# A change to a kernel

A Trainium2 kernel in Tile. Each change is traced through the code before it is run; then its result is given, and at the end why.

## The inputs

From the reference program:

~~~python
kernel_name = 'mk_sandwich_d2_jaxref_r8_2c8213'
~~~

The reference program's inputs, by name, type and shape:

~~~text
L0_attn_x: float32 [1, 1024, 256]
L0_attn_w_qkv: float32 [6144, 256]
L0_attn_w_out: float32 [256, 2048]
L0_ffn_W_up: float32 [1024, 256]
L0_ffn_W_gate: float32 [1024, 256]
L0_ffn_W_down: float32 [256, 1024]
L1_attn_Wdq: float32 [64, 256]
L1_attn_Wuq: float32 [256, 64]
L1_attn_Wdkv: float32 [64, 256]
L1_attn_Wuk: float32 [256, 64]
L1_attn_Wuv: float32 [256, 64]
L1_attn_Wo: float32 [256, 256]
L1_ffn_lut: float32 [16]
L1_ffn_gate_idx: int32 [688, 256]
L1_ffn_up_idx: int32 [688, 256]
L1_ffn_down_idx: int32 [256, 688]
~~~

## The kernel

This version passes the check below.

~~~python
import math
from contextlib import ExitStack
import concourse.bass as bass
import concourse.tile as tile
from concourse import mybir
from concourse.masks import make_causal_mask, make_identity
from concourse._compat import with_exitstack
F16 = mybir.dt.float16
BF16 = mybir.dt.bfloat16
F32 = mybir.dt.float32
I32 = mybir.dt.int32
AF = mybir.ActivationFunctionType
ALU = mybir.AluOpType
AX = mybir.AxisListType
PSUM = bass.MemoryType.PSUM
P = 128
T = 1024
NT = T // P
C = 256
H = 16
HD = 128
E0 = 1024
E1 = 688
EPS = 1e-5
XS = 16.0
WS = 256.0
QS = 8.0
QEV = QS / (XS * WS)
OWS = 1024.0
ASC = QS * OWS
LNP = 12.0 * math.log(2.0)
MSC = 1.0 / (QS * QS * 4.0)
ESC = 1.0 / (QS * QS * math.sqrt(HD))
VMS = 1024.0
G1S = 1024.0
H1S = 2.0 ** -20
D1S = 1024.0
QT = 2
GROUPS = [((h, h + 1), ((0, 4), (4, 8))) for h in range(0, 12, 2)]
GROUPS += [((12, 13, 14, 15), ((0, 2), (2, 4), (4, 6), (6, 8)))]
DB = 2
DM = 2
LEAD = 3
PRATE = 1.2
KB = 5
VB = 3
OTB = 4
PTB = 3
GB = 3
MTB = 3
AP32, APH, QP32, QPH = 3, 4, 2, 3
SLOT = 3.8
PREP0 = 60.0
PSTEP = 1.0
RATE = 1.0
HI_MOD, HI_DVE = 2, 1
POST = ((0, 2), (2, 4), (4, 6), (6, 8))
TAGS = (("m", "p"), ("m", "p"), ("m", "p"), ("m", "p", "o"))
SLOTB = 5.0
LOP = 0.75
L0ONLY = False
@with_exitstack
def sandwich(ctx, tc, x, wqk, wv, wo, wu, wg, wd, wdc, wuq, wuqn, wdqn, wukn, wuvn, wot,
             lut, eidx, sgn, out):
    nc = tc.nc
    pool = lambda c, name, bufs, **k: c.enter_context(tc.tile_pool(name=name, bufs=bufs, **k))
    cp = pool(ctx, "const", 1)
    ps = pool(ctx, "ps", 1, space=PSUM)
    wp = pool(ctx, "work", 2)
    pw = pool(ctx, "weights", 1)
    kp = pool(ctx, "kv", 1)
    proj = ExitStack()
    ap = pool(proj, "proj", 1)
    qp = None
    def bank(tag, name):
        return ps.tile([P, 512], F32, tag=tag, name=name)
    def split(hi, lo, src, scale):
        nc.scalar.activation(hi, src, AF.Copy, scale=scale)
        nc.vector.scalar_tensor_tensor(lo, src, scale, hi, ALU.mult, ALU.subtract)
    def mm(dst, pairs, start=True, stop=True):
        n = len(pairs)
        for k, (l, r) in enumerate(pairs):
            nc.tensor.matmul(dst, l, r, start=start and k == 0, stop=stop and k == n - 1)
    def ln_stats(srcs, name):
        n = len(srcs)
        mv = wp.tile([P, n, 2], F32, tag="mv", name=f"mv_{name}")
        for i, s in enumerate(srcs):
            st = wp.tile([P, 6], F32, tag="bst", bufs=4, name=f"st_{name}_{i}")
            nc.vector.bn_stats(st, s)
            nc.vector.bn_aggr(mv[:, i, :], st)
        v = wp.tile([P, n], F32, tag="lnv", name=f"v_{name}")
        nc.vector.tensor_scalar(v, mv[:, :, 1], EPS, None, ALU.add)
        y = wp.tile([P, n], F32, tag="lny", name=f"y_{name}")
        nc.vector.tensor_scalar(y.bitcast(I32), v.bitcast(I32), -0.5, float(0x5F3759DF), ALU.mult, ALU.add)
        t = wp.tile([P, n], F32, tag="lnt", name=f"t_{name}")
        for _ in range(3):
            nc.vector.tensor_tensor(t, y, y, ALU.mult)
            nc.vector.scalar_tensor_tensor(t, t, -0.5, v, ALU.mult, ALU.mult)
            nc.vector.scalar_tensor_tensor(y, t, 1.5, y, ALU.add, ALU.mult)
        m = wp.tile([P, n], F32, tag="lnm", name=f"m_{name}")
        nc.vector.scalar_tensor_tensor(m, mv[:, :, 0], -1.0, y, ALU.mult, ALU.mult)
        return y, m
    def ln_apply(dst, src, y, m, i, eng):
        eng.tensor_scalar(dst, src, y[:, i:i + 1], m[:, i:i + 1], ALU.mult, ALU.add)
    def norm_T(src, n, name, tag, hi=None, lo=None, full=None):
        y, m = ln_stats([src[:, i, :] for i in range(n)], name)
        xn = wp.tile([P, n, C], F32, tag="xn", bufs=1, name=f"xn_{name}")
        for i in range(n):
            ln_apply(xn[:, i, :], src[:, i, :], y, m, i, nc.gpsimd if i % 2 else nc.vector)
        pt = bank(tag, f"xt_{name}")
        for ct in range(2):
            for i in range(n):
                nc.tensor.transpose(pt[:, (ct * n + i) * P:(ct * n + i + 1) * P], xn[:, i, ct * P:(ct + 1) * P], ident)
        pv = pt[:, :2 * n * P].rearrange("p (c t) -> p c t", c=2)
        if full is not None:
            nc.scalar.copy(full, pv)
        else:
            split(hi, lo, pv, XS)
    def residual(xc, src, n, name):
        y, m = ln_stats([src(i) for i in range(n)], name)
        for i in range(n):
            r = wp.tile([P, C], F32, tag="res", bufs=1, name=f"r_{name}_{i}")
            ln_apply(r, src(i), y, m, i, nc.gpsimd)
            nc.gpsimd.tensor_tensor(xc[:, i, :], xc[:, i, :], r, ALU.add)
    def softmax_tile(s, n, w, hw, scale, sums, name, hi_dve):
        nb = wp.tile([P, n], F32, tag="nb", bufs=4, name=f"nb{name}")
        if n == 1:
            sv = s[:, :w]
        else:
            sv = s[:, :n * hw].rearrange("p (n k) -> p n k", n=n)[:, :, :w]
        nc.vector.tensor_reduce(nb, sv, AX.X, ALU.max, negate=True)
        nc.vector.tensor_scalar(nb, nb, scale, LNP, ALU.mult, ALU.add)
        rp, pb, hb = (ap, AP32, APH) if qp is None else (qp, QP32, QPH)
        p32 = rp.tile([P, n * w], F32, tag="p32", bufs=pb, name=f"p{name}")
        for u in range(n):
            nc.scalar.activation(p32[:, u * w:(u + 1) * w], s[:, u * hw:u * hw + w], AF.Exp,
                                 bias=nb[:, u:u + 1], scale=scale, accum_out=sums[u])
        ph = rp.tile([P, 2, n * w], F16, tag="phl", bufs=hb, name=f"ph{name}")
        if hi_dve:
            nc.vector.tensor_copy(ph[:, 0, :], p32)
        else:
            nc.scalar.copy(ph[:, 0, :], p32)
        c = n * w if qp is None else int(n * w * LOP) // 64 * 64
        nc.gpsimd.tensor_tensor(ph[:, 1, :c], p32[:, :c], ph[:, 0, :c], ALU.subtract)
        if c < n * w:
            nc.vector.tensor_tensor(ph[:, 1, c:], p32[:, c:], ph[:, 0, c:], ALU.subtract)
        return ph.rearrange("p a k -> p (a k)")
    ident = cp.tile([P, P], F32, name="ident")
    make_identity(nc, ident)
    acc = cp.tile([P, NT, C], F32, name="acc")
    xTh = ap.tile([P, 2, T], F16, name="xTh")
    xTl = ap.tile([P, 2, T], F16, name="xTl")
    for t0 in range(0, NT, 2):
        xc = ap.tile([P, 2, C], F32, tag="lf", bufs=2, name=f"xi{t0}")
        for i in range(2):
            (nc.sync, nc.scalar)[i].dma_start(out=xc[:, i, :], in_=x[(t0 + i) * P:(t0 + i + 1) * P, :])
        sl = slice(t0 * P, (t0 + 2) * P)
        norm_T(xc, 2, f"l0{t0}", "mp"[t0 // 2 % 2], xTh[:, :, sl], xTl[:, :, sl])
    wsp, kts, qts, vts, ots, wos, raws = {}, {}, {}, {}, {}, {}, {}
    pairs, sums, pos, rbs = {}, {}, {}, {}
    def w_load(kind, a):
        if kind in "qk":
            t = ap.tile([P, 2, P], F32, tag="wqkr", bufs=2, name=f"wr{kind}{a}")
            nc.sync.dma_start(out=t, in_=wqk[a[0], :, "qk".index(kind)])
        else:
            t = ap.tile([P, 2, C], F32, tag="wraw", bufs=1, name=f"wr{kind}{a}")
            nc.sync.dma_start(out=t, in_=(wv if kind == "v" else wo)[a[0]])
        raws[kind, a] = t
    def w_split(kind, a):
        if kind in "qk":
            t = ap.tile([P, 2, 2, P], F16, tag="wqks", bufs=2, name=f"ws{kind}{a}")
        elif kind == "v":
            t = ap.tile([P, 2, 2, C], F16, tag="wvs", name=f"ws{kind}{a}")
        else:
            t = kp.tile([P, 2, 2, C], F16, tag="wos", bufs=2, name=f"ws{kind}{a}")
        split(t[:, 0], t[:, 1], raws.pop((kind, a)), OWS if kind == "o" else WS)
        wsp[kind, a] = t
    def qk_piece(kind, a, store, n, d0, c0, w):
        key = a if kind == "q" else a[0]
        if key not in store:
            store[key] = (ap if kind == "q" else kp).tile([P, 2, n], F16, tag=kind, bufs=KB if kind == "k" else 2,
                                                          name=f"{kind}{a}")
        dst, ws = store[key], wsp[kind, a]
        pq = bank("p", f"p{kind}{a}_{d0}")
        mm(pq[:, :w], [(ws[:, i, ct, :], b[:, ct, c0:c0 + w])
                       for i, b in ((0, xTh), (0, xTl), (1, xTh)) for ct in range(2)])
        split(dst[:, 0, d0:d0 + w], dst[:, 1, d0:d0 + w], pq[:, :w], QEV)
        if kind == "q" and a[0] in LATE:
            nc.sync.dma_start(out=qd[a[0] - LATE[0], :, :, c0:c0 + w], in_=dst[:, :, d0:d0 + w])
    def q_load(h, t0, nt):
        qts[h, t0, 1] = kp.tile([P, 2, nt * P], F16, tag="qb", bufs=3, name=f"ql{h}_{t0}")
        nc.sync.dma_start(out=qts[h, t0, 1], in_=qd[h - LATE[0], :, :, t0 * P:(t0 + nt) * P])
    def v_piece(g, i):
        if g not in vts:
            vts[g] = kp.tile([P, 2, NT, C], F16, tag="v", bufs=VB, name=f"v{g}")
        ws, vt = wsp["v", (g,)], vts[g]
        pv = bank("p", f"pv{g}_{i}")
        for j in range(2):
            mm(pv[:, j * C:(j + 1) * C], [(b[:, ct, (i + j) * P:(i + j + 1) * P], ws[:, a, ct, :])
                                          for a, b in ((0, xTh), (1, xTh), (0, xTl)) for ct in range(2)])
        pvv = pv.rearrange("p (i c) -> p i c", i=2)
        split(vt[:, 0, i:i + 2, :], vt[:, 1, i:i + 2, :], pvv, QEV)
    def stage_a(h, t0, i, pk, pi, pn):
        nm = f"{h}_{i}"
        if pi == 0:
            pairs[pk] = wp.tile([P, 2 * NT, pn * P], F16, tag="pT", bufs=PTB, name=f"pT{nm}")
            sums[pk] = wp.tile([P, pn], F32, tag="sm", bufs=6, name=f"sm{nm}")
        pT, sm, qt, kt = pairs[pk], sums[pk], qts[(h, t0, 1) if h in LATE else (h, t0)], kts[h]
        qs = slice((i - t0) * P, (i - t0 + 1) * P)
        s = ps.tile([P, T], F32, tag="s", bufs=2, name=f"s{nm}")
        for a, b in ((0, 0), (0, 1), (1, 0)):
            for j in range(2):
                js = slice(j * 512, (j + 1) * 512)
                nc.tensor.matmul(s[:, js], qt[:, a, qs], kt[:, b, js],
                                 start=(a == 0 and b == 0), stop=(a == 1))
        ph = softmax_tile(s, 1, T, T, ESC, [sm[:, pi:pi + 1]], nm, False)
        nc.sync.dma_start_transpose(out=pT[:, :, pi * P:(pi + 1) * P], in_=ph)
    def stage_b0(pk, n):
        ri = wp.tile([P, n], F32, tag="ri", bufs=3, name=f"ri{pk}")
        nc.vector.reciprocal(ri, sums.pop(pk))
        pr = bank("p", f"pr{pk}")
        for i in range(n):
            nc.tensor.transpose(pr[:, i * P:(i + 1) * P], ri[:, i:i + 1].to_broadcast([P, P]), ident)
        rbs[pk] = wp.tile([P, n * P], F32, tag="rb", name=f"rb{pk}")
        nc.scalar.copy(rbs[pk], pr[:, :n * P])
    def stage_b1(h, pk, n, part):
        if part == 0:
            pos[pk] = bank("o", f"po{pk}")
        vt, pT, po = vts[h // 2], pairs[pk], pos[pk]
        hc = (h % 2) * HD
        kbs = range(part * NT // n, (part + 1) * NT // n)
        mm(po[:, :n * P], [(vt[:, a, kb, hc:hc + HD], pT[:, b * NT + kb, :])
                           for kb in kbs for a, b in ((0, 0), (0, 1), (1, 0))], part == 0, part == n - 1)
    def stage_b2(h, t0, i0, pk, n, nt):
        if i0 == t0:
            ots[h, t0] = kp.tile([P, 2, nt * P], F16, tag="ot", bufs=OTB, name=f"ot{h}_{t0}")
        ot = ots[h, t0]
        o32 = wp.tile([P, n * P], F32, tag="o32", name=f"o32{pk}")
        nc.vector.tensor_tensor(o32, pos.pop(pk)[:, :n * P], rbs.pop(pk), ALU.mult)
        os_ = slice((i0 - t0) * P, (i0 - t0 + n) * P)
        nc.scalar.copy(ot[:, 0, os_], o32)
        nc.gpsimd.tensor_tensor(ot[:, 1, os_], o32, ot[:, 0, os_], ALU.subtract)
    def out_proj(heads, t0, t1, i, first):
        n = min(2, t1 - i)
        pa = bank("m", f"pa{heads[0]}_{i}")
        for u in range(n):
            qs = slice((i + u - t0) * P, (i + u - t0 + 1) * P)
            mm(pa[:, u * C:(u + 1) * C], [(ots[h, t0][:, a, qs], wsp["o", (h // 2,)][:, b, h % 2, :])
                                          for h in heads for a, b in ((0, 0), (0, 1), (1, 0))])
        dst = acc[:, i:i + n, :].rearrange("p u c -> p (u c)")
        if first:
            nc.scalar.activation(dst, pa[:, :n * C], AF.Copy, scale=1.0 / ASC)
        else:
            nc.vector.scalar_tensor_tensor(dst, pa[:, :n * C], 1.0 / ASC, dst, ALU.mult, ALU.add)
    mk = mv_ = None
    prep_done = []
    ev = []
    chunk_at = {}
    def at(slot, f, *a):
        ev.append((slot, len(ev), f, a))
    LATE = GROUPS[-1][0]
    dp = pool(ctx, "dram", 1, space=bass.MemoryType.DRAM)
    qd = dp.tile([len(LATE), P, 2, T], F16, name="qd")
    need = []
    u = pk = 0
    for gi, (heads, chunks) in enumerate(GROUPS):
        if gi < len(GROUPS) - 1:
            order = [(h, c, [c] if h == heads[-1] else []) for h in heads for c in chunks]
        else:
            order = [(h, c, [c] if h == heads[-1] else []) for c in chunks for h in heads]
        for h, (t0, t1), done in order:
            nt = t1 - t0
            if True:
                if t0 == 0:
                    if h % 2 == 0:
                        need += [(u + DB + 1, v_piece, "v", (h // 2,), (h // 2, i)) for i in range(0, NT, 2)]
                    need += [(u, qk_piece, "k", (h,), ("k", (h,), kts, T, j, j, 512)) for j in (0, 512)]
                if h not in LATE:
                    need.append((u, qk_piece, "q", (h, t0), ("q", (h, t0), qts, nt * P, 0, t0 * P, nt * P)))
                else:
                    if t0 == 0:
                        need += [(u - 2, qk_piece, "q", (h, j), ("q", (h, j), qts, 512, 0, j * P, 512)) for j in (0, 4)]
                    at(u - 2.5, q_load, h, t0, nt)
                for i0 in range(t0, t1, QT):
                    n = min(QT, t1 - i0)
                    for pi in range(n):
                        at(u + pi, stage_a, h, t0, i0 + pi, pk, pi, n)
                        at(u + n + DB + pi + 0.4, stage_b1, h, pk, n, pi)
                    at(u + n + DB + 0.3, stage_b0, pk, n)
                    at(u + n + DB + n - 0.2, stage_b2, h, t0, i0, pk, n, nt)
                    pk += 1
                    u += n
            for k, i in enumerate(range(t0, t1, 2) if done else ()):
                for hs in [heads[j:j + 4] for j in range(0, len(heads), 4)]:
                    at(u + DB + 3 + k + 0.6, out_proj, hs, t0, t1, i, gi == 0)
            chunk_at[t0] = u + DB + 5
    last = 1e9
    wfirst = {}
    for d, f, kind, key, a in sorted(need, key=lambda t: -t[0]):
        last = min(d - LEAD, last - 1.0 / PRATE)
        at(last, f, *a)
        wfirst[kind, key] = last
    for (kind, key), sl in list(wfirst.items()):
        if kind == "v":
            wfirst["o", key] = sl + 10
    for (kind, key), sl in wfirst.items():
        at(sl - 4, w_load, kind, key)
        at(sl - 1.5, w_split, kind, key)
    proj_end = max(e[0] for e in ev if e[2] in (qk_piece, v_piece, w_split))
    ub = 12 * NT
    def clock(slot):
        return slot * SLOT + max(0, slot - ub) * (SLOTB - SLOT)
    def l0_stream():
        nonlocal qp, mk, mv_
        t = -1e9
        for slot, _, f, a in sorted(ev, key=lambda e: e[:2]):
            if clock(slot) > t:
                t = clock(slot)
                yield t
            if slot > proj_end and qp is None:
                while not prep_done:
                    yield t
                proj.close()
                qp = pool(ctx, "post", 1)
                mk = qp.tile([P, 8, T], F16, name="mk")
                mv_ = qp.tile([P, NT, H, 2, 16], F16, name="mvv")
            f(*a)
    tq = {}
    gwd = dp.tile([6, P, 2, 768], F16, name="gwd")
    E = {}
    def prep_stream(t):
        yield t
        sg = E["sg"] = cp.tile([P, 4], F32, name="sg")
        nc.sync.dma_start(out=sg, in_=sgn)
        ones = cp.tile([P, P], F32, name="ones")
        nc.gpsimd.memset(ones, 1.0)
        E["idb"] = cp.tile([P, P], BF16, name="idb")
        make_identity(nc, E["idb"])
        E["cmask"] = cp.tile([P, P], BF16, name="cmask")
        make_causal_mask(nc, E["cmask"], -1e30)
        yield t
        ab = cp.tile([P, 3, 4], F32, name="ab")
        wsrc = {"u": wu, "g": wg, "d": wd}
        def raw_load(nm, j, k):
            raw = ap.tile([P, 512], F32, tag="praw", bufs=2, name=f"r{k}{nm}{j}")
            nc.sync.dma_start(out=raw, in_=wsrc[nm][:, j * 512:(j + 1) * 512])
            return raw
        for k, nm in enumerate("ugd"):
            for j in range(4):
                raw = raw_load(nm, j, "a")
                nc.scalar.activation(raw, raw, AF.Abs, accum_out=ab[:, k, j:j + 1])
                t += 3 * PSTEP
                yield t
        asum = cp.tile([P, 3], F32, name="asum")
        nc.vector.tensor_reduce(asum, ab, AX.X, ALU.add)
        pa = bank("m", "pabs")
        nc.tensor.matmul(pa[:, :3], ones, asum, start=True, stop=True)
        tsc = cp.tile([P, 3], F32, name="tsc")
        nc.vector.tensor_scalar(tsc, pa[:, :3], 1.0 / (E0 * C), 1e-8, ALU.mult, ALU.add)
        thr = cp.tile([P, 2, 3], F32, name="thr")
        nc.vector.tensor_scalar(thr[:, 0, :], tsc, 0.5, None, ALU.mult)
        nc.vector.tensor_scalar(thr[:, 1, :], tsc, -0.5, None, ALU.mult)
        E["tanh"] = cp.tile([P, 1], F32, name="tanh_s")
        nc.vector.tensor_scalar(E["tanh"], tsc[:, 0:1], 0.5 / XS, None, ALU.mult)
        ysc = E["ysc"] = cp.tile([P, 1], F32, name="ysc")
        nc.vector.tensor_tensor(ysc, tsc[:, 0:1], tsc[:, 1:2], ALU.mult)
        nc.vector.tensor_tensor(ysc, ysc, tsc[:, 2:3], ALU.mult)
        for k, nm in enumerate("ugd"):
            tq[nm] = pw.tile([P, 2048], F16, name=f"tq{nm}")
            for j in range(4):
                sl = slice(j * 512, (j + 1) * 512)
                raw = raw_load(nm, j, "q")
                ng = ap.tile([P, 512], F16, tag="png", name=f"ng{nm}{j}")
                nc.vector.tensor_scalar(ng, raw, thr[:, 1, k:k + 1], None, ALU.is_lt)
                nc.vector.scalar_tensor_tensor(tq[nm][:, sl], raw, thr[:, 0, k:k + 1], ng, ALU.is_gt, ALU.subtract)
                t += 3 * PSTEP
                yield t
        wdcs = E["wdcs"] = pw.tile([P, 2, P], F32, name="wdcs")
        nc.sync.dma_start(out=wdcs, in_=wdc)
        qkw = E["qkw"] = pw.tile([P, T], F32, name="qkw")
        nc.sync.dma_start(out=qkw[64:128, :], in_=wuq)
        nat = ap.tile([P, 3, 2, 64], F32, tag="praw", bufs=2, name="nat")
        for j, src in enumerate((wuqn, wukn, wuvn)):
            nc.sync.dma_start(out=nat[:, j], in_=src)
        wots = ap.tile([P, 2, C], F32, tag="praw", bufs=2, name="wots")
        nc.sync.dma_start(out=wots, in_=wot)
        wdqs = ap.tile([64, C], F32, tag="png", name="wdqs")
        nc.sync.dma_start(out=wdqs, in_=wdqn)
        t += 3 * PSTEP
        yield t
        pg = bank("m", "pg")
        mm(pg[:64, :64], [(nat[:, 0, j, :], nat[:, 1, j, :]) for j in range(2)])
        gs = ap.tile([64, 64], F32, tag="pix", name="gs")
        nc.vector.tensor_copy(gs, pg[:64, :64])
        t += PSTEP
        yield t
        pve = bank("m", "pve")
        mm(pve[:64, :C], [(nat[:, 2, j, :], wots[:, j, :]) for j in range(2)])
        vef = E["vef"] = pw.tile([64, C], F32, name="vef")
        nc.vector.tensor_copy(vef, pve[:64, :C])
        t += PSTEP
        yield t
        pke = bank("m", "pke")
        nc.tensor.matmul(pke[:64, :C], gs, wdqs, start=True, stop=True)
        kview = qkw[:64, :].rearrange("p (h f d) -> p h f d", h=H, f=4)
        pview = pke[:64, :C].rearrange("p (h d) -> p h d", h=H)
        for f in range(4):
            nc.vector.tensor_copy(kview[:, :, f, :], pview)
        t += PSTEP
        yield t
        lt = cp.tile([P, 16], F32, name="lt")
        nc.sync.dma_start(out=lt, in_=lut)
        ltv = lt.rearrange("p (a b) -> p a b", b=2)
        ltd = cp.tile([P, 8], F32, name="ltd")
        nc.vector.tensor_tensor(ltd, ltv[:, :, 1], ltv[:, :, 0], ALU.subtract)
        for e in range(6):
            st = ap.tile([P, 2, 768], F16, tag="pst", name=f"gs{e}")
            for c0 in range(0, 768, 256):
                sl = slice(c0, c0 + 256)
                ix = ap.tile([P, 256], I32, tag="pix", name=f"ix{e}_{c0}")
                nc.sync.dma_start(out=ix, in_=eidx[:, e, sl])
                bits = ap.tile([P, 4, 256], I32, tag="pbits", name=f"bits{e}_{c0}")
                for b in range(4):
                    nc.vector.tensor_scalar(bits[:, b, :], ix, 1 << b, None, ALU.bitwise_and)
                lf = ap.tile([P, 4, 256], F32, tag="lf", bufs=2, name=f"lf{e}_{c0}")
                stk = []
                for j in range(8):
                    d = len(stk)
                    nc.gpsimd.tensor_scalar(lf[:, d, :], bits[:, 0, :], ltd[:, j:j + 1], ltv[:, j, 0:1],
                                            ALU.mult, ALU.add)
                    stk.append(1)
                    while len(stk) > 1 and stk[-1] == stk[-2]:
                        d = len(stk) - 1
                        nc.vector.copy_predicated(lf[:, d - 1, :], bits[:, stk.pop(), :], lf[:, d, :])
                        stk[-1] += 1
                    if j % 2:
                        t += 2 * PSTEP
                        yield t
                split(st[:, 0, sl], st[:, 1, sl], lf[:, 0, :], G1S if c0 < 512 else D1S)
            nc.sync.dma_start(out=gwd[e], in_=st)
        prep_done.append(1)
    def glu(nm, tag, ne, grp, rows, ta, tb, td, tscale, hscale, yscale, n, t0):
        w = n * P
        hh = None
        for e in range(ne):
            r = rows(e)
            if e % grp == 0:
                hh = qp.tile([P, 2, grp, w], F16, tag="hh", name=f"hh{nm}_{e}")
            pu = bank(tag(), f"pu{nm}_{e}")
            mm(pu[:r, :w], ta(e))
            mm(pu[:r, w:2 * w], tb(e))
            t = qp.tile([P, w], F32, tag="ft", name=f"ft{nm}_{e}")
            nc.scalar.activation(t[:r], pu[:r, :w], AF.Tanh, scale=tscale if isinstance(tscale, float) else tscale[:r])
            h32 = qp.tile([P, w], F32, tag="fh", name=f"fh{nm}_{e}")
            nc.vector.scalar_tensor_tensor(h32[:r], t[:r], 1.0, pu[:r, :w], ALU.add, ALU.mult)
            nc.vector.scalar_tensor_tensor(h32[:r], h32[:r], hscale, pu[:r, w:2 * w], ALU.mult, ALU.mult)
            nc.scalar.copy(hh[:r, 0, e % grp, :], h32[:r])
            nc.gpsimd.tensor_tensor(hh[:r, 1, e % grp, :], h32[:r], hh[:r, 0, e % grp, :], ALU.subtract)
            yield 1.5
            if e % grp == grp - 1:
                py = bank(tag(), f"py{nm}_{e}")
                for i in range(n):
                    mm(py[:, i * C:(i + 1) * C],
                       [p for k in range(e - grp + 1, e + 1) for p in td(k, hh[:rows(k), :, k % grp, i * P:(i + 1) * P])])
                dst = acc[:, t0:t0 + n, :].rearrange("p n c -> p (n c)")
                if e < grp:
                    nc.scalar.activation(dst, py[:, :n * C], AF.Copy, scale=yscale)
                else:
                    nc.vector.scalar_tensor_tensor(dst, py[:, :n * C], yscale, dst, ALU.mult, ALU.add)
                yield 2
    def norm_split(xc, n, nm, tag):
        xh = qp.tile([P, 2, n * P], F16, tag="xh", name=f"xh{nm}")
        xl = qp.tile([P, 2, n * P], F16, tag="xl", name=f"xl{nm}")
        norm_T(xc, n, nm, tag(), xh, xl)
        return xh, xl
    def ffn0(xc, t0, n, tag):
        xh, xl = norm_split(xc, n, f"f0{t0}", tag)
        yield 4
        wv_ = {k: tq[k].rearrange("p (c e) -> p c e", c=2) for k in "ug"}
        tm = lambda k: lambda e: [(wv_[k][:, ct, e * P:(e + 1) * P], b[:, ct, :]) for ct in range(2) for b in (xh, xl)]
        wd_ = tq["d"].rearrange("p (e c) -> p e c", e=8)
        td = lambda e, h: [(h[:, a, :], wd_[:, e, :]) for a in range(2)]
        yield from glu(f"f0{t0}", tag, 8, 4, lambda e: P, tm("u"), tm("g"), td, E["tanh"], 1.0 / (2 * XS * XS),
                       E["ysc"], n, t0)
    def ffn1(xc, t0, n, tag):
        gwt = {}
        def load(e):
            gwt[e] = qp.tile([P, 2, 768], F16, tag="gw", bufs=GB, name=f"gw{t0}_{e}")
            nc.sync.dma_start(out=gwt[e], in_=gwd[e])
        load(0)
        load(1)
        xh, xl = norm_split(xc, n, f"f1{t0}", tag)
        yield 4
        rows = lambda e: min(P, E1 - e * P)
        def tm(c):
            def terms(e):
                if c == 0 and e + 2 < 6 and e + 2 not in gwt:
                    load(e + 2)
                return [(gwt[e][:, a, c + ct * P:c + ct * P + rows(e)], b[:, ct, :])
                        for a, b in ((0, xh), (0, xl), (1, xh)) for ct in range(2)]
            return terms
        td = lambda e, h: [(h[:, a, :], gwt[e][:rows(e), b, 512:768]) for a, b in ((0, 0), (0, 1), (1, 0))]
        yield from glu(f"f1{t0}", tag, 6, 2, rows, tm(0), tm(256), td, 0.5 / (XS * G1S), H1S,
                       0.5 / (XS * XS * G1S * G1S * H1S * D1S), n, t0)
    kv_done = set()
    hcount = [0]
    def stack(dst, src, col, nm):
        w = src.shape[-1]
        sg = E["sg"]
        a = qp.tile([P, 256], F16, tag="sa", bufs=2, name=f"sa{nm}")
        nc.scalar.activation(a[:, :w], src, AF.Copy, scale=sg[:, col:col + 1])
        nc.vector.scalar_tensor_tensor(dst, src, sg[:, col + 1:col + 2], a[:, :w], ALU.mult, ALU.add)
    def mla(xc, t0, n, tag):
        w = n * P
        xf = qp.tile([P, 2, w], F32, tag="xf", name=f"xf{t0}")
        norm_T(xc, n, f"m{t0}", tag(), full=xf)
        yield 4
        pc = bank(tag(), f"pc{t0}")
        mm(pc[:, :w], [(E["wdcs"][:, ct, :], xf[:, ct, :]) for ct in range(2)])
        cq = qp.tile([P, w], F32, tag="cq", name=f"cq{t0}")
        nc.scalar.copy(cq, pc[:, :w])
        yield 1.5
        mq = qp.tile([P, 8, w], F16, tag="mq", name=f"mq{t0}")
        for j in range(8):
            wj = E["qkw"][:, j * P:(j + 1) * P]
            pk = bank(tag(), f"pk{t0}_{j}")
            nc.tensor.matmul(pk[:, :w], wj[:64], cq[:64, :], start=True, stop=True)
            stack(mk[:, j, t0 * P:t0 * P + w], pk[:, :w], 0, f"k{t0}_{j}")
            pq = bank(tag(), f"pmq{t0}_{j}")
            lastq = nc.tensor.matmul(pq[:, :w], wj[64:], cq[64:, :], start=True, stop=True)
            stack(mq[:, j, :], pq[:, :w], 2, f"q{t0}_{j}")
            yield 1.5
        pv = bank(tag(), f"pmv{t0}")
        for i in range(n):
            nc.tensor.matmul(pv[:, i * C:(i + 1) * C], cq[:64, i * P:(i + 1) * P], E["vef"], start=True, stop=True)
        for i in range(n):
            pvv = pv[:, i * C:(i + 1) * C].rearrange("p (h d) -> p h d", h=H)
            split(mv_[:, t0 + i, :, 0, :], mv_[:, t0 + i, :, 1, :], pvv, VMS)
        kv_done.add(t0)
        yield 2
        while any(c0 not in kv_done for c0, _ in POST if c0 < t0):
            yield 1
        tiles = []
        for ti in range(t0, t0 + n):
            nh = {1: 8, 2: 4, 3: 2, 4: 2}.get(ti + 1, 1)
            tiles += [(ti, nh, h0) for h0 in range(0, H, nh)]
        pend, pys, sms = [], {}, {}
        def second(ti, nh, hs, pT):
            if ti not in pys:
                pys[ti] = bank("y", f"pmy{ti}")
            py = pys[ti]
            nk = nh * (ti + 1)
            for u, h in enumerate(hs):
                for kb in range(ti + 1):
                    b = u * (ti + 1) + kb
                    nc.tensor.matmul(py[:, h * 32:h * 32 + 32], pT[:, b, :],
                                     mv_[:, kb, h].rearrange("p a d -> p (a d)"), start=(kb == 0), stop=False)
                    nc.tensor.matmul(py[:, h * 32:h * 32 + 16], pT[:, nk + b, :], mv_[:, kb, h, 0, :],
                                     start=False, stop=(kb == ti))
            if hs[-1] == H - 1:
                sm = sms[ti]
                y32 = wp.tile([P, H, 16], F32, tag="res", bufs=1, name=f"my{ti}")
                nc.vector.tensor_reduce(y32, py.rearrange("p (h a d) -> p h d a", h=H, a=2), AX.X, ALU.add)
                ri = wp.tile([P, H], F32, tag="mri", name=f"mri{ti}")
                nc.vector.tensor_scalar(sm, sm, VMS, None, ALU.mult)
                nc.vector.reciprocal(ri, sm)
                nc.vector.tensor_tensor(acc[:, ti, :].rearrange("p (h d) -> p h d", h=H), y32,
                                        ri.rearrange("p (h o) -> p h o", o=1).to_broadcast([P, H, 16]), ALU.mult)
        for ti, nh, h0 in tiles:
            i = ti - t0
            kw = (ti + 1) * P
            hw = {1: 128, 2: 256, 3: 512, 4: 512}.get(ti + 1, T)
            if h0 == 0:
                sms[ti] = wp.tile([P, H], F32, tag="msm", name=f"msm{ti}")
            s = ps.tile([P, T], F32, tag="s", bufs=2, name=f"ms{ti}_{h0}")
            hs = [h0 + k for k in range(0, nh, 2)] + [h0 + k for k in range(1, nh, 2)]
            for u, h in enumerate(hs):
                r0 = (h % 2) * 64
                for c in range(0, kw, 512):
                    cw = min(512, kw - c)
                    m = nc.tensor.matmul(s[:, u * hw + c:u * hw + c + cw], mq[r0:r0 + 64, h // 2, i * P:(i + 1) * P],
                                         mk[r0:r0 + 64, h // 2, c:c + cw], start=True, stop=c + cw < kw)
                    if i == 0:
                        tc.add_manual_dep(m.ins, lastq.ins.name, mybir.DependencyInfo(
                            mybir.DependencyClass.NoSync, mybir.DependencyReason.DATA), reason="issue order")
                nc.tensor.matmul(s[:, u * hw + kw - P:u * hw + kw], E["idb"], E["cmask"], start=False, stop=True)
            hcount[0] += 1
            ph = softmax_tile(s, nh, kw, hw, MSC, [sms[ti][:, h:h + 1] for h in hs], f"m{ti}_{h0}",
                              hcount[0] % HI_MOD < HI_DVE)
            pT = qp.tile([P, 2 * nh * (ti + 1), P], F16, tag="mpT", bufs=MTB, name=f"mpT{ti}_{h0}")
            nc.sync.dma_start_transpose(out=pT, in_=ph)
            pend.append((ti, nh, hs, pT))
            if len(pend) > DM:
                second(*pend.pop(0))
            yield 2.2 * nh * (ti + 1) / 8
        for p in pend:
            second(*p)
            yield 1
    held = {}
    def acquire(k, n):
        while held.get(k, 0) >= n:
            yield 0.5
        held[k] = held.get(k, 0) + 1
    def post_stream(t, t0, t1, tags):
        yield t
        n = t1 - t0
        k = [0]
        def tag():
            k[0] += 1
            return tags[k[0] % len(tags)]
        xc = None
        def parts():
            yield from acquire("xs", 3)
            nonlocal xc
            xc = qp.tile([P, n, C], F32, tag="xs", bufs=3, name=f"xs{t0}")
            for i in range(n):
                nc.sync.dma_start(out=xc[:, i, :], in_=x[(t0 + i) * P:(t0 + i + 1) * P, :])
            residual(xc, lambda i: acc[:, t0 + i, :], n, f"a{t0}")
            yield 3
            for k, f in enumerate((ffn0, mla, ffn1)):
                yield from acquire(k % 2, 1)
                yield from f(xc, t0, n, tag)
                held[k % 2] -= 1
                residual(xc, lambda i: acc[:, t0 + i, :], n, f"{k}{t0}")
                yield 3
            for i in range(n):
                nc.sync.dma_start(out=out[(t0 + i) * P:(t0 + i + 1) * P, :], in_=xc[:, i, :])
            held["xs"] -= 1
        for d in parts():
            t += d * RATE
            yield t
    streams = [l0_stream()]
    if not L0ONLY:
        streams.append(prep_stream(PREP0))
        streams += [post_stream(clock(chunk_at[t0]), t0, t1, tags) for (t0, t1), tags in zip(POST, TAGS)]
    heap = [(-1e9, k, g) for k, g in enumerate(streams)]
    while heap:
        heap.sort(key=lambda e: e[:2])
        _, k, g = heap.pop(0)
        try:
            heap.append((next(g), k, g))
        except StopIteration:
            pass
    if L0ONLY:
        for i in range(NT):
            nc.sync.dma_start(out=out[i * P:(i + 1) * P, :], in_=acc[:, i, :])
_INS = ["x", "wqk", "wv", "wo", "wu", "wg", "wd", "wdc", "wuq", "wuqn", "wdqn", "wukn", "wuvn", "wot",
        "lut", "eidx", "sgn"]
def _layout(i):
    import numpy as np
    a = np.ascontiguousarray
    ct = lambda w: w.T.reshape(2, P, -1).transpose(1, 0, 2)
    w = i["L0_attn_w_qkv"]
    qk = w[:2 * H * HD].reshape(2, H, HD, 2, P)
    nat = lambda w: w.reshape(2, P, -1).transpose(1, 0, 2)
    ex = np.zeros((P, 6, 768), np.int32)
    for k, nm in enumerate(("gate", "up")):
        ix = np.zeros((768, C), np.int32)
        ix[:E1] = i[f"L1_ffn_{nm}_idx"]
        ex[:, :, k * 256:k * 256 + 256] = ix.reshape(6, P, 2, P).transpose(3, 0, 2, 1).reshape(P, 6, 256)
    ix = np.zeros((768, C), np.int32)
    ix[:E1] = i["L1_ffn_down_idx"].T
    ex[:, :, 512:] = ix.reshape(6, P, C).transpose(1, 0, 2)
    blk = np.arange(P) // 16 % 4
    sgn = np.empty((P, 4), np.float32)
    for c, m in ((0, blk % 2), (2, blk // 2)):
        sgn[:, c] = QS * (1 - 2 * m)
        sgn[:, c + 1] = QS * m
    wuq = i["L1_attn_Wuq"].T.reshape(64, H, 1, 16)
    d = {
        "x": i["L0_attn_x"][0],
        "wqk": qk.transpose(1, 4, 0, 3, 2),
        "wv": w[2 * H * HD:].reshape(8, 256, 2, P).transpose(0, 3, 2, 1),
        "wo": i["L0_attn_w_out"].T.reshape(8, 2, HD, C).transpose(0, 2, 1, 3),
        "wu": ct(i["L0_ffn_W_up"]).reshape(P, 2 * E0),
        "wg": ct(i["L0_ffn_W_gate"]).reshape(P, 2 * E0),
        "wd": i["L0_ffn_W_down"].T.reshape(8, P, C).transpose(1, 0, 2).reshape(P, 8 * C),
        "wdc": np.concatenate([ct(i["L1_attn_Wdkv"]), ct(i["L1_attn_Wdq"])], axis=2),
        "wuq": np.broadcast_to(wuq, (64, H, 4, 16)).reshape(64, H * 64),
        "wuqn": nat(i["L1_attn_Wuq"]),
        "wdqn": i["L1_attn_Wdq"],
        "wukn": nat(i["L1_attn_Wuk"]),
        "wuvn": nat(i["L1_attn_Wuv"]),
        "wot": nat(i["L1_attn_Wo"].T),
        "lut": np.broadcast_to(i["L1_ffn_lut"], (P, 16)),
        "eidx": ex,
        "sgn": sgn,
    }
    return {k: a(d[k]) for k in _INS}
def kernel(**inputs):
    import numpy as np
    import concourse.bacc as bacc
    from concourse.bass_utils import run_bass_kernel_spmd
    arrays = _layout({k: np.asarray(v) for k, v in inputs.items()})
    nc = bacc.Bacc("TRN2", target_bir_lowering=False, num_devices=1)
    args = [nc.dram_tensor(f"in_{k}", arrays[k].shape, mybir.dt.from_np(arrays[k].dtype),
                           kind="ExternalInput").ap() for k in _INS]
    args.append(nc.dram_tensor("out_0", (T, C), F32, kind="ExternalOutput").ap())
    with tile.TileContext(nc) as tc:
        sandwich(tc, *args)
    r = run_bass_kernel_spmd(nc, [{f"in_{k}": arrays[k] for k in _INS}], core_ids=[0])
    return r.results[0]["out_0"].reshape(1, T, C)
~~~

## The check

Each version is built for the chip and then run in the instruction-level simulator with its race detector on. The run must end, and the outputs must be finite and agree with the reference within bounds. A version can fail by a data race, a semaphore race, a deadlock, NaN or inf, wrong values, a read of memory that it has not written, or a refusal by the build. The simulator fills memory that was never written with NaN and refuses most reads of bytes that still belong to an earlier tile. Tile gives a tile its slot at its first write; tiles of one tag take their slots in the order in which the code first writes them, while other ready work may be reordered; a deadlock over slots is found when the kernel is built.

## Change 1, to the kernel above

~~~diff
--- before.py
+++ after.py
@@ -42,8 +42,8 @@
 DM = 2
 LEAD = 3
 PRATE = 1.2
-KB = 5
-VB = 3
+KB = 3
+VB = 2
 OTB = 4
 PTB = 3
 GB = 3
@@ -53,12 +53,11 @@
 PREP0 = 60.0
 PSTEP = 1.0
 RATE = 1.0
-HI_MOD, HI_DVE = 2, 1
+HI_MOD, HI_DVE = 3, 1
 POST = ((0, 2), (2, 4), (4, 6), (6, 8))
 TAGS = (("m", "p"), ("m", "p"), ("m", "p"), ("m", "p", "o"))
 SLOTB = 5.0
 LOP = 0.75
-L0ONLY = False
 @with_exitstack
 def sandwich(ctx, tc, x, wqk, wv, wo, wu, wg, wd, wdc, wuq, wuqn, wdqn, wukn, wuvn, wot,
              lut, eidx, sgn, out):
@@ -156,6 +155,10 @@
             (nc.sync, nc.scalar)[i].dma_start(out=xc[:, i, :], in_=x[(t0 + i) * P:(t0 + i + 1) * P, :])
         sl = slice(t0 * P, (t0 + 2) * P)
         norm_T(xc, 2, f"l0{t0}", "mp"[t0 // 2 % 2], xTh[:, :, sl], xTl[:, :, sl])
+    alt = [0]
+    def pbank(name):
+        alt[0] += 1
+        return bank("pm"[alt[0] % 2], name)
     wsp, kts, qts, vts, ots, wos, raws = {}, {}, {}, {}, {}, {}, {}
     pairs, sums, pos, rbs = {}, {}, {}, {}
     def w_load(kind, a):
@@ -178,10 +181,12 @@
     def qk_piece(kind, a, store, n, d0, c0, w):
         key = a if kind == "q" else a[0]
         if key not in store:
-            store[key] = (ap if kind == "q" else kp).tile([P, 2, n], F16, tag=kind, bufs=KB if kind == "k" else 2,
-                                                          name=f"{kind}{a}")
+            if kind == "k" and a[0] in LATE:
+                store[key] = kp.tile([P, 2, n], F16, tag="kb", bufs=len(LATE), name=f"{kind}{a}")
+            else:
+                store[key] = ap.tile([P, 2, n], F16, tag=kind, bufs=KB if kind == "k" else 2, name=f"{kind}{a}")
         dst, ws = store[key], wsp[kind, a]
-        pq = bank("p", f"p{kind}{a}_{d0}")
+        pq = pbank(f"p{kind}{a}_{d0}")
         mm(pq[:, :w], [(ws[:, i, ct, :], b[:, ct, c0:c0 + w])
                        for i, b in ((0, xTh), (0, xTl), (1, xTh)) for ct in range(2)])
         split(dst[:, 0, d0:d0 + w], dst[:, 1, d0:d0 + w], pq[:, :w], QEV)
@@ -192,9 +197,12 @@
         nc.sync.dma_start(out=qts[h, t0, 1], in_=qd[h - LATE[0], :, :, t0 * P:(t0 + nt) * P])
     def v_piece(g, i):
         if g not in vts:
-            vts[g] = kp.tile([P, 2, NT, C], F16, tag="v", bufs=VB, name=f"v{g}")
+            if 2 * g in LATE:
+                vts[g] = kp.tile([P, 2, NT, C], F16, tag="vb", bufs=len(LATE) // 2, name=f"v{g}")
+            else:
+                vts[g] = ap.tile([P, 2, NT, C], F16, tag="v", bufs=VB, name=f"v{g}")
         ws, vt = wsp["v", (g,)], vts[g]
-        pv = bank("p", f"pv{g}_{i}")
+        pv = pbank(f"pv{g}_{i}")
         for j in range(2):
             mm(pv[:, j * C:(j + 1) * C], [(b[:, ct, (i + j) * P:(i + j + 1) * P], ws[:, a, ct, :])
                                           for a, b in ((0, xTh), (1, xTh), (0, xTl)) for ct in range(2)])
@@ -218,7 +226,7 @@
     def stage_b0(pk, n):
         ri = wp.tile([P, n], F32, tag="ri", bufs=3, name=f"ri{pk}")
         nc.vector.reciprocal(ri, sums.pop(pk))
-        pr = bank("p", f"pr{pk}")
+        pr = pbank(f"pr{pk}")
         for i in range(n):
             nc.tensor.transpose(pr[:, i * P:(i + 1) * P], ri[:, i:i + 1].to_broadcast([P, P]), ident)
         rbs[pk] = wp.tile([P, n * P], F32, tag="rb", name=f"rb{pk}")
@@ -242,7 +250,7 @@
         nc.gpsimd.tensor_tensor(ot[:, 1, os_], o32, ot[:, 0, os_], ALU.subtract)
     def out_proj(heads, t0, t1, i, first):
         n = min(2, t1 - i)
-        pa = bank("m", f"pa{heads[0]}_{i}")
+        pa = pbank(f"pa{heads[0]}_{i}")
         for u in range(n):
             qs = slice((i + u - t0) * P, (i + u - t0 + 1) * P)
             mm(pa[:, u * C:(u + 1) * C], [(ots[h, t0][:, a, qs], wsp["o", (h // 2,)][:, b, h % 2, :])
@@ -426,8 +434,12 @@
                 stk = []
                 for j in range(8):
                     d = len(stk)
-                    nc.gpsimd.tensor_scalar(lf[:, d, :], bits[:, 0, :], ltd[:, j:j + 1], ltv[:, j, 0:1],
-                                            ALU.mult, ALU.add)
+                    if j % 2:
+                        nc.gpsimd.tensor_scalar(lf[:, d, :], bits[:, 0, :], ltd[:, j:j + 1], ltv[:, j, 0:1],
+                                                ALU.mult, ALU.add)
+                    else:
+                        nc.scalar.activation(lf[:, d, :], bits[:, 0, :], AF.Identity, bias=ltv[:, j, 0:1],
+                                             scale=ltd[:, j:j + 1])
                     stk.append(1)
                     while len(stk) > 1 and stk[-1] == stk[-2]:
                         d = len(stk) - 1
@@ -445,7 +457,7 @@
         for e in range(ne):
             r = rows(e)
             if e % grp == 0:
-                hh = qp.tile([P, 2, grp, w], F16, tag="hh", name=f"hh{nm}_{e}")
+                hh = qp.tile([P, 2, grp, w], F16, tag="hh", bufs=2, name=f"hh{nm}_{e}")
             pu = bank(tag(), f"pu{nm}_{e}")
             mm(pu[:r, :w], ta(e))
             mm(pu[:r, w:2 * w], tb(e))
@@ -469,8 +481,8 @@
                     nc.vector.scalar_tensor_tensor(dst, py[:, :n * C], yscale, dst, ALU.mult, ALU.add)
                 yield 2
     def norm_split(xc, n, nm, tag):
-        xh = qp.tile([P, 2, n * P], F16, tag="xh", name=f"xh{nm}")
-        xl = qp.tile([P, 2, n * P], F16, tag="xl", name=f"xl{nm}")
+        xh = qp.tile([P, 2, n * P], F16, tag="xh", bufs=2, name=f"xh{nm}")
+        xl = qp.tile([P, 2, n * P], F16, tag="xl", bufs=2, name=f"xl{nm}")
         norm_T(xc, n, nm, tag(), xh, xl)
         return xh, xl
     def ffn0(xc, t0, n, tag):
@@ -484,6 +496,7 @@
                        E["ysc"], n, t0)
     def ffn1(xc, t0, n, tag):
         gwt = {}
+        yield from acquire("gw", 1)
         def load(e):
             gwt[e] = qp.tile([P, 2, 768], F16, tag="gw", bufs=GB, name=f"gw{t0}_{e}")
             nc.sync.dma_start(out=gwt[e], in_=gwd[e])
@@ -502,6 +515,7 @@
         td = lambda e, h: [(h[:, a, :], gwt[e][:rows(e), b, 512:768]) for a, b in ((0, 0), (0, 1), (1, 0))]
         yield from glu(f"f1{t0}", tag, 6, 2, rows, tm(0), tm(256), td, 0.5 / (XS * G1S), H1S,
                        0.5 / (XS * XS * G1S * G1S * H1S * D1S), n, t0)
+        held["gw"] -= 1
     kv_done = set()
     hcount = [0]
     def stack(dst, src, col, nm):
@@ -512,15 +526,15 @@
         nc.vector.scalar_tensor_tensor(dst, src, sg[:, col + 1:col + 2], a[:, :w], ALU.mult, ALU.add)
     def mla(xc, t0, n, tag):
         w = n * P
-        xf = qp.tile([P, 2, w], F32, tag="xf", name=f"xf{t0}")
+        xf = qp.tile([P, 2, w], F32, tag="xf", bufs=2, name=f"xf{t0}")
         norm_T(xc, n, f"m{t0}", tag(), full=xf)
         yield 4
         pc = bank(tag(), f"pc{t0}")
         mm(pc[:, :w], [(E["wdcs"][:, ct, :], xf[:, ct, :]) for ct in range(2)])
-        cq = qp.tile([P, w], F32, tag="cq", name=f"cq{t0}")
+        cq = qp.tile([P, w], F32, tag="cq", bufs=2, name=f"cq{t0}")
         nc.scalar.copy(cq, pc[:, :w])
         yield 1.5
-        mq = qp.tile([P, 8, w], F16, tag="mq", name=f"mq{t0}")
+        mq = qp.tile([P, 8, w], F16, tag="mq", bufs=2, name=f"mq{t0}")
         for j in range(8):
             wj = E["qkw"][:, j * P:(j + 1) * P]
             pk = bank(tag(), f"pk{t0}_{j}")
@@ -566,6 +580,7 @@
                 nc.vector.reciprocal(ri, sm)
                 nc.vector.tensor_tensor(acc[:, ti, :].rearrange("p (h d) -> p h d", h=H), y32,
                                         ri.rearrange("p (h o) -> p h o", o=1).to_broadcast([P, H, 16]), ALU.mult)
+        yield from acquire("tiles", 1)
         for ti, nh, h0 in tiles:
             i = ti - t0
             kw = (ti + 1) * P
@@ -596,6 +611,7 @@
         for p in pend:
             second(*p)
             yield 1
+        held["tiles"] -= 1
     held = {}
     def acquire(k, n):
         while held.get(k, 0) >= n:
@@ -618,7 +634,7 @@
             residual(xc, lambda i: acc[:, t0 + i, :], n, f"a{t0}")
             yield 3
             for k, f in enumerate((ffn0, mla, ffn1)):
-                yield from acquire(k % 2, 1)
+                yield from acquire(k % 2, 2)
                 yield from f(xc, t0, n, tag)
                 held[k % 2] -= 1
                 residual(xc, lambda i: acc[:, t0 + i, :], n, f"{k}{t0}")
@@ -629,10 +645,8 @@
         for d in parts():
             t += d * RATE
             yield t
-    streams = [l0_stream()]
-    if not L0ONLY:
-        streams.append(prep_stream(PREP0))
-        streams += [post_stream(clock(chunk_at[t0]), t0, t1, tags) for (t0, t1), tags in zip(POST, TAGS)]
+    streams = [l0_stream(), prep_stream(PREP0)]
+    streams += [post_stream(clock(chunk_at[t0]), t0, t1, tags) for (t0, t1), tags in zip(POST, TAGS)]
     heap = [(-1e9, k, g) for k, g in enumerate(streams)]
     while heap:
         heap.sort(key=lambda e: e[:2])
@@ -641,9 +655,6 @@
             heap.append((next(g), k, g))
         except StopIteration:
             pass
-    if L0ONLY:
-        for i in range(NT):
-            nc.sync.dma_start(out=out[i * P:(i + 1) * P, :], in_=acc[:, i, :])
 _INS = ["x", "wqk", "wv", "wo", "wu", "wg", "wd", "wdc", "wuq", "wuqn", "wdqn", "wukn", "wuvn", "wot",
         "lut", "eidx", "sgn"]
 def _layout(i):
~~~

### Trace

1. The diff by hunk.
- KB 5 to 3, VB 3 to 2, HI_MOD 2 to 3; `L0ONLY` removed.
- `pbank` alternates PSUM tags "m" and "p" for `pq`, `pv`, `pr`, `pa`.
- `qk_piece`: k of heads 12-15 goes to `kp` tag "kb" (4 slots); k of heads 0-11 moves from `kp` to `ap` (tag "k", 3 slots).
- `v_piece`: g = 6, 7 go to `kp` tag "vb" (2 slots); g = 0-5 move to `ap` (tag "v", 2 slots).
- LUT tree: even j runs as a ScalarE Identity from int32 `bits`.
- `qp` tags hh, xh, xl, xf, cq, mq get `bufs=2`.
- New trace-time locks "gw" and "tiles"; `acquire(k % 2, 2)` lets two streams into one phase.

2. Are the moved k and v tiles read after `proj.close()`? The close comes at the first event with `slot > proj_end`. Heads 0-11 take u = 0..95, 8 each; the last group starts at u = 96.
In the last group `order` is chunk-major, so chunk (0,2) gives h12, h13, h14, h15 at u = 96, 98, 100, 102. Deadlines d of the last needs:
- h14: v7 ×4 at 103, k at 100, q at 98.
- h15: k at 102, q at 100.
- h12: v6 at 99, k at 96, q at 94.
- h13: k at 98, q at 96.

The largest d is 103, so the last piece sits at 103 − LEAD = 100. The w_split for kinds q, k, v sits 1.5 before the first piece.

3. The "o" weights also count, since `w_split` is in the `proj_end` set: `wfirst["o", key] = sl + 10`. The four v7 pieces fall at 100, 99.17, 98.33, 97.5, so `wfirst["v",(7,)]` = 97.5, o = 107.5, and its `w_split` is at 106. So `proj_end` = 106.

4. The last readers of the moved tiles. Head 11 covers u = 88..95. Its last pair has u = 94, n = 2. `stage_a` reads `kts[11]` at 94 and 95. `stage_b1` reads `vts[5]` at 94+2+2+pi+0.4 = 98.4 and 99.4. Both lie below 106, so every read of an `ap` k or v tile is traced before the close. The q of heads 12-15 is reloaded into `kp` "qb", and `ots` and `wos` remain in `kp`.

5. Slot cycle on tag "k" (3 slots)? The needs come to 48 non-late-style entries per 48 slots or fewer: per head pair 4 v, 4 k and 4 q pieces over 16 slots. At 0.83 spacing this does not accumulate, except near the end, where 24 pieces for heads 12-15 pack backwards from 100 to about 100 − 23×0.833 = 80.8.
Head 11's needs (q d=92, k and q d=88) and head 10's v5 (d=83) are pushed behind these. Sorted order: q(11,4) with d=92 lands at about 80, then three d=88 entries at 79.2..77.5. So k11 is first written near 77.5-79.
k11 needs the slot of k8, whose last read is at 71. That comes earlier in trace order, so no cycle forms.

6. Continuing backwards. q(10,4) with d=84 lands at 76.7; v5 ×4 with d=83 at 75.8..73.3; three d=80 entries (k10 ×2, q(10,0)) at 72.5..70.8; q(9,4) with d=76 at 70; d=72 entries at 69 and below, where `d - LEAD` takes over again.
k10, first written near 71, needs k7's slot, read until 63. That closes.
v5 is first written at 73.3 and needs v3's slot with VB = 2. v3 (heads 6, 7) is last read at 62+4+1.4 = 67.4, which is earlier. In steady state, v(g) with d = 16g+3 is written from 16g − 2.5 or a little before, against v(g−2), last read at 16g − 12.6.

7. Tag "q" (2 slots) is unchanged in slot count. Its PSUM tag now alternates, and each piece's bank is released by the `split` traced directly after it. A one-slot bank whose writers and readers are adjacent in trace order likely waits on later work only if its own destination slot, or that of an earlier holder of the tag, does; for the q slot that wait existed with "p" alone, though it can now hold "m" too.
`pbank` users in the L0 stream interleave with prep's "m" banks. `pabs`, `pg`, `pve` and `pke` are each read before the next `yield`, so none is held across streams.

8. Space after the close. `kp` held k 5×4 KiB + v 3×8 KiB = 44 KiB; it now holds kb 16 + vb 16 = 32 KiB, saving 12. `ap` gains 12 + 16 = 28 KiB, so the projection phase grows by 16 KiB. `qp` gains hh 4, xh 1, xl 1, xf 2, cq 1, mq 4 = 13 KiB, a net gain of 1 KiB.

9. Projection-phase total in KiB per partition.
- `cp`: ident 0.5, acc 8, ones 0.5, idb and cmask 0.5, small items about 0.3; about 9.8.
- `wp`: xn 2, res 1, pT 3×8 = 24, rb 2, o32 2, small items about 1; about 32.
- `pw`: tq 12, wdcs 1, qkw 4, vef 1; 18.
- `kp`: 32, wos 4, qb 3, ot 4×2 = 8; 47.
- `ap`: xT 8, lf 8, wqkr 2, wraw 2, wqks 2, wvs 2, q 4, p32 12, phl 16, praw 4, png 1, pix 1, pst 3, pbits 4, k 12, v 16; 97.

The sum is about 204. The Trainium skill, "SBUF — State Buffer", gives about 208 KiB usable. This is within 5 KiB, so in bytes: cp ≈ 10,080; wp ≈ 31,744 + 960 = 32,704; pw 18,432; kp 48,128; ap 99,328; total ≈ 208,672 against about 212,800. It fits by about 4 KiB.

10. Post-phase total: 107 KiB outside `qp`. Inside: mk 16, mvv 8, p32 8, phl 12, hh 8, ft 1, fh 1, xh/xl 4, gw 9, sa 1, xf 4, cq 2, mq 8, mpT 12, xs 6; 100. The sum is 207.
In bytes: 109,344 + 102,400 = 111,744 is a slip; the sum is 211,744, about 1 KiB under about 212,800. The largest mpT is 16 blocks × 256 B = 4 KiB, as counted. It fits narrowly.

11. ScalarE leaf: `lf = Identity(ltd*bits + ltv)`, with `bits[:, 0]` equal to 0 or 1. This is the same affine as the GpSimd form, with fp32 [P,1] scale and bias. The Trainium skill, "ScalarE: Activation LUTs", states that ACTIVATE computes func(scale·in + bias) in fp32. On an int32 input the Trainium skill does not say; conversion of 0 and 1 would be exact.

12. Two streams per phase. PSUM banks: in `glu`, `pu` and `py` are read before each `yield`; in `mla`, `pc`, `pk`, `pq` and `pv` likewise. Bank "y" is held across yields, but only under the "tiles" lock. hh, xh, xl, cq and mq live across yields, with one live per stream and two slots. FIFO reuse of hh: stream A may write hh twice while B's hh is still live, but the free slot is A's own earlier one, released at its `py`. gw (3 slots) is guarded by "gw".

13. Lock deadlock in tracing? Key 1 is held through `mla` while waiting on `kv_done` of earlier chunks. Streams start in order of `chunk_at`, 8 slots apart, and at most three hold "xs". A later stream could hold key 1 while waiting on `kv_done` of an earlier one only if it overtook that stream, and equal step lengths up to `kv_done` keep the order. A later stream taking "tiles" first is harmless, since `kv_done` already guarantees the mk columns it reads.

14. No certain fault was found. The riskiest points are the post-phase SBUF total, about 1 KiB under the limit, and the int32 ScalarE input. The moved `vts[5]` read at 99.4 is closed by `proj_end` = 106. The version is expected to pass.

Verdict before the run: it passes the check (chance of passing: 62 in 100).

### Result

The version passed the check.

## Why change 1 passed

A near version deadlocked:

~~~text
DeadlockException: Deadlock detected!
Tile gw4_3_11396 (needed by I-11397, InstDMACopy from kernel.py::502) is waiting for a slot of tag 'gw' of pool 'post' (bufs=3); all of that tag's slots are held by gw4_0_11246, gw4_1_11248, gw4_2_11374.
Tile pmy6_11002 (needed by I-11003, InstMatmult from kernel.py::569) is waiting for a slot of tag 'y' of pool 'ps' (bufs=1); all of that tag's slots are held by pmy5_10558.
Tile mpT5_14_11030 (needed by I-11031, InstDmaTransposeAnt from kernel.py::604) is waiting for a slot of tag 'mpT' of pool 'post' (bufs=3); all of that tag's slots are held by mpT6_0_10889, mpT6_1_10958, mpT6_2_11000.
[cut]
~~~

From that version to this one:

~~~diff
--- before.py
+++ after.py
@@ -54,10 +54,9 @@
 PSTEP = 1.0
 RATE = 1.0
-HI_MOD, HI_DVE = 2, 1
+HI_MOD, HI_DVE = 3, 1
 POST = ((0, 2), (2, 4), (4, 6), (6, 8))
 TAGS = (("m", "p"), ("m", "p"), ("m", "p"), ("m", "p", "o"))
 SLOTB = 5.0
 LOP = 0.75
-L0ONLY = False
 @with_exitstack
 def sandwich(ctx, tc, x, wqk, wv, wo, wu, wg, wd, wdc, wuq, wuqn, wdqn, wukn, wuvn, wot,
@@ -498,4 +497,5 @@
     def ffn1(xc, t0, n, tag):
         gwt = {}
+        yield from acquire("gw", 1)
         def load(e):
             gwt[e] = qp.tile([P, 2, 768], F16, tag="gw", bufs=GB, name=f"gw{t0}_{e}")
@@ -516,4 +516,5 @@
         yield from glu(f"f1{t0}", tag, 6, 2, rows, tm(0), tm(256), td, 0.5 / (XS * G1S), H1S,
                        0.5 / (XS * XS * G1S * G1S * H1S * D1S), n, t0)
+        held["gw"] -= 1
     kv_done = set()
     hcount = [0]
@@ -580,4 +581,5 @@
                 nc.vector.tensor_tensor(acc[:, ti, :].rearrange("p (h d) -> p h d", h=H), y32,
                                         ri.rearrange("p (h o) -> p h o", o=1).to_broadcast([P, H, 16]), ALU.mult)
+        yield from acquire("tiles", 1)
         for ti, nh, h0 in tiles:
             i = ti - t0
@@ -610,4 +612,5 @@
             second(*p)
             yield 1
+        held["tiles"] -= 1
     held = {}
     def acquire(k, n):
@@ -643,8 +646,6 @@
             t += d * RATE
             yield t
-    streams = [l0_stream()]
-    if not L0ONLY:
-        streams.append(prep_stream(PREP0))
-        streams += [post_stream(clock(chunk_at[t0]), t0, t1, tags) for (t0, t1), tags in zip(POST, TAGS)]
+    streams = [l0_stream(), prep_stream(PREP0)]
+    streams += [post_stream(clock(chunk_at[t0]), t0, t1, tags) for (t0, t1), tags in zip(POST, TAGS)]
     heap = [(-1e9, k, g) for k, g in enumerate(streams)]
     while heap:
@@ -655,7 +656,4 @@
         except StopIteration:
             pass
-    if L0ONLY:
-        for i in range(NT):
-            nc.sync.dma_start(out=out[i * P:(i + 1) * P, :], in_=acc[:, i, :])
 _INS = ["x", "wqk", "wv", "wo", "wu", "wg", "wd", "wdc", "wuq", "wuqn", "wdqn", "wukn", "wuvn", "wot",
         "lut", "eidx", "sgn"]
~~~

The easiest place to break is `acquire(k % 2, 2)`. It lets two streams into `mla`, where bank "y" has one slot and "mpT" has three, both live across yields. The earlier kernel's `acquire(k % 2, 1)` kept a second stream out. Here `yield from acquire("tiles", 1)`, released by `held["tiles"] -= 1` after the last `second(*p)`, does that for the tile loop.

The rule comes from the code and the message: a tile keeps its slot until its last access, so interleaved streams can each hold what the other needs.

The near version lacks this lock, and its message shows the cycle:
- `pmy6` waits for "y", held by `pmy5`.
- `pmy5` is released only after head 15, so it needs `mpT5_14`.
- `mpT5_14` waits on `mpT6_0`, `mpT6_1` and `mpT6_2`, whose readers are matmuls into `pmy6`.

Row tile 5 belongs to chunk (4, 6) and row tile 6 to chunk (6, 8), two different streams.

`gw4_3` waits only on tiles of its own stream, so it is likely downstream of that cycle. Whether `acquire("gw", 1)` is needed is not run. The build found the deadlock, so no program came out. The pass is a simulator result and settles nothing about the chip.

The trace in hindsight. Step 12 decided it: "y" is held "only under the "tiles" lock". It omitted "mpT", the other half of the cycle, and step 14 left the locks out of its riskiest points.

Step 5's "48 non-late-style entries per 48 slots or fewer" is only a loose bound: 12 per 16 slots gives 36. Step 10's 111,744 was corrected in place to 211,744.

Step 7 closed on the passing code, untraced: q(11,0), written at 77.5, needs q(10,0)'s slot, read until 83. Steps 9 and 10 estimated the small tiles. Step 13 guessed that streams keep their order.

The result settles the space fit, those slot waits, and the int32 ScalarE input in the simulator only.

To carry over. When a trace-time lock is widened so that two generator streams interleave, list every tag whose tile stays live across a `yield`. For each one, find either enough slots for both streams or an inner lock that spans first write to last read.
